# A change to a kernel

A Trainium2 kernel in raw Bass. Each change is traced through the code before it is run; then its result is given, and at the end why.

## The kernel

This version passes the check below. Parts that the changes do not touch are left out, as marked.

~~~python
import numpy as np
# ... lines 2 to 7 stand in the diff
F16 = mybir.dt.float16
BF16 = mybir.dt.bfloat16
ALU = mybir.AluOpType
ACT = mybir.ActivationFunctionType
AXX = mybir.AxisListType.X
# ... lines 13 to 15 left out
        self.sem, self.n = sem, 0
    def up(self):
        self.n += 1
        return 1
class Bank:
    def __init__(self, t, full, free):
        self.t, self.full, self.free, self.n = t, full, free, 0
    def use(self):
        self.n += 1
        return Use(self.t, self.full, self.free, self.n)
class Use:
    def __init__(self, t, full, free, n):
        self.t, self.full, self.free, self.n, self.before = t, full, free, n, n - 1
@dataclass
class Stage:
    tensor: Callable
    vector: Callable
    scalar: Callable
    gpsimd: Callable
    sync: Callable
@dataclass
class Guest:
    steps: int
    take: Callable
    tensor: Callable
    vector: Callable
    scalar: Callable
    gpsimd: Callable
# ... lines 44 to 49 stand in the diff
    ctx = ExitStack()
    with ctx:
        sem = lambda n: ctx.enter_context(nc.semaphore(n))
        NB = 48960
# ... lines 54 to 56 left out
        BK = [Bank(banks[i], sem(f"full{i}"), sem(f"free{i}")) for i in range(8)]
        top = [0]
        def place(n):
            top[0] = base + n
        def alloc(n):
            o = top[0]
            top[0] += n
            assert top[0] <= NB, top[0]
            return big[:, o:o + n]
        X = alloc(32 * 128).rearrange("p (t c) -> p t c", c=128)
# ... lines 67 to 73 left out
        WA = alloc(4096)
        WF = alloc(6400)
        WM = alloc(768)
        CT = alloc(16)
        MODS = [alloc(4 * 16).rearrange("p (k b) -> p k b", k=4) for _ in range(2)]
        GA = alloc(16 * 256).rearrange("p (b k) -> p b k", b=16)
# ... lines 80 to 101 left out
        ld_wa, ld_wf, ld_wm, ld_wi, ld_tri = (sem(f"ld_{n}") for n in ("wa", "wf", "wm", "wi", "tri"))
        ld_bias, ld_wg = sem("ld_bias"), sem("ld_wg")
        st_table = sem("st_table")
        st_gates, ld_ga, ld_gf = sem("st_gates"), sem("ld_ga"), sem("ld_gf")
        st_out = sem("st_out")
# ... lines 107 to 112 left out
        gated = sem("gated")
# ... lines 114 to 116 left out
        def fence():
# ... lines 118 to 126 left out
            def sync(e):
                for other in "pvag":
                    e.wait_ge(done[other], n)
            return Stage(meet("p"), meet("v"), meet("a"), meet("g"), sync)
        def act(e, o, i, f, bias=0.0, scale=1.0):
            return e.activation(o, i, f, bias=bias, scale=scale)
        def mm(e, o, l, r_, start, stop):
            return e.matmul(o, l, r_, start=start, stop=stop, skip_group_check=True)
        residuals = [0]
        def residual_vector(e, n, tile, y, gcol):
            if n >= 2:
                e.wait_ge(added, n - 1)
            return e.tensor_tensor(TMP[n % 2], y, GA[:, tile // 2, gcol:gcol + 128], ALU.mult)
        def residual_gpsimd(e, n, tile):
            e.tensor_tensor(X[:, tile, :], X[:, tile, :], TMP[n % 2], ALU.add).then_inc(added, 1)
# ... lines 142 to 149 left out
        def rstd_gpsimd(e, own, n, k0, signal):
            e.tensor_scalar(rs[:, k0:k0 + n], mv[:, k0:k0 + n, 1], 1e-5, None, ALU.add).then_inc(own.sem, own.up())
            e.wait_ge(own.sem, own.n)
            e.tensor_tensor(rs[:, k0:k0 + n], rs[:, k0:k0 + n], EPS[:, 0:n], ALU.pow).then_inc(signal, 1)
        def by_places(c):
# ... lines 155 to 157 left out
        class Norm:
# ... lines 159 to 169 left out
            def stats(self, e, c, i0=0, i1=4):
                if self.c0 == 0:
                    e.wait_ge(ld_x[c], 16)
                elif i0 == 0:
                    e.wait_ge(added, self.r0 - 32 + self.ready(c))
                stats_vector(e, self.ov, [X[:, self.tiles(c)[i], :] for i in range(i0, i1)], self.slot(c) + i0, mean_made if i1 == 4 else None)
            def rstd(self, e, c):
                e.wait_ge(mean_made, self.c0 + c + 1)
                rstd_gpsimd(e, self.og, 4, self.slot(c), rstd_made)
            def normed(self, e, c, i0=0, i1=4):
# ... lines 180 to 190 left out
            def turn(self, e, c):
# ... lines 192 to 198 left out
            def modulated(self, e, c, dst):
# ... lines 200 to 209 left out
            def modulated_tiles(self, e, c, dst):
# ... lines 211 to 219 left out
            def wait_made(self, e, c):
                s = self.slots["ln", c]
                e.wait_ge(s.free, s.n)
        def start_up():
            def sync(e):
# ... lines 225 to 231 left out
                for k in range(8):
                    e.dma_start(X[:, 4 * k:4 * k + 4, :], dr["x"][:, 4 * k:4 * k + 4, :]).then_inc(ld_x[k], 16)
# ... lines 234 to 236 left out
                e.dma_start(WF[:, 6144:6312], dr["wf0"][:, 6144:6312]).then_inc(ld_wg, 16)
                e.dma_start(TRI, dr["tri"]).then_inc(ld_tri, 16)
            def vector(e):
                e.wait_ge(ld_small, 16)
                e.tensor_copy(IDB, IDF)
                e.tensor_copy(IDX[:, 0:64], IDF[:, 64:128])
                e.tensor_copy(IDX[:, 64:128], IDF[:, 0:64])
                e.memset(EPS[:, 0:16], -0.5).then_inc(constants_made, 1)
            def tensor(e):
                e.wait_ge(constants_made, 1)
            return Stage(tensor, vector, nothing, tensor, sync)
        class Modulation:
# ... lines 249 to 264 left out
            def scalar(self, e):
                e.wait_ge(ld_wm, 32 * (self.k + 1))
                act(e, self.sc, CT, ACT.Silu).then_inc(silu_made, 1)
            def gate(self, e, dst, tmp, src, u):
                own = self.own
                e.tensor_scalar(tmp, src, 0.0, 2.0, ALU.is_ge, ALU.mult)
                e.tensor_scalar(dst, src, -1.0, 0.25, ALU.mult, ALU.max).then_inc(own.sem, own.up())
# ... lines 272 to 275 left out
            def vector(self, e, ug, uc):
# ... lines 277 to 285 left out
                self.gate(e, self.gr[0:16, :], self.tmp[0:16, :], ug.t[0:16, 0:256], ug).then_inc(gates_made, 1)
            def sync(self, e):
                e.wait_ge(gates_made, self.k + 1)
                e.dma_start(dr["gates"], self.gr[0:16, :]).then_inc(st_gates, 16)
                e.wait_ge(st_gates, 16 * (self.k + 1))
                e.dma_start(GA[:, :, 0:128], dr["gates"][:, 0:128].partition_broadcast(128)).then_inc(ld_ga, 16)
        def second_gates(e, k):
            e.dma_start(GA[:, :, 128:256], dr["gates"][:, 128:256].partition_broadcast(128)).then_inc(ld_gf, 16)
# ... lines 294 to 297 left out
            def tensor(e):
                m.tensor(e, ug, uc)
                e.wait_ge(ld_emb, 32)
                mm(e, ut.t[0:16, :], emb[0:32, :], oh[0:32, :], True, True).then_inc(ut.full, 1)
            def vector(e):
                m.vector(e, ug, uc)
                e.wait_ge(ut.full, ut.n)
                e.tensor_copy(gsb[0:16, :], ut.t[0:16, :]).then_inc(ut.free, 1)
            def sync(e):
                e.wait_ge(ut.free, ut.n)
                e.dma_start(dr["scratch"], gsb[0:16, :]).then_inc(st_table, 16)
                m.sync(e)
                second_gates(e, 0)
# ... lines 311 to 318 left out
        def wide_attention(layer):
            causal = layer == 0
            top[0] = base
            own_v, own_g = Own(sem(f"wide_v{layer}")), Own(sem(f"wide_g{layer}"))
# ... lines 323 to 348 left out
            p0, r0, b0, c0 = 128 * wides[0], residuals[0], 16 * wides[0], 64 * wides[0]
            wides[0] += 1
            residuals[0] += 32
            ring = BK[5:8]
            taken = [0]
            slots = {}
            hosted = not causal
            last = 128 + 2
            guests_at = 120 if causal else 112
            ahead = 2 if causal else 1
            v_at = (2, 3, 4, 7)
            def take(*key, ring=ring):
                slots[key] = ring[taken[0] % len(ring)].use()
                taken[0] += 1
# ... lines 363 to 386 left out
            norm = Norm(own_v, own_g, MODS[layer % 2], 0, slots, r0)
            def hosted_step(i, step):
                first = {1: (0, 2), 2: (2, 5), 3: (5, 8)}.get(i, (0, 0))
                for u in range(*first):
                    step(-1, -1, -1, u)
                if i >= 4:
                    for u in (2 * i - 8, 2 * i - 7):
                        step(-1, 0, 0, u)
            def fill(e, s):
                if s.before:
                    e.wait_ge(s.free, s.before)
                return s.t
            def empty(e, s):
                e.wait_ge(s.full, s.n)
                return s.t
# ... lines 402 to 465 left out
            def scores(e, p):
# ... lines 467 to 474 left out
                bank = [banks[2 * (p % 2) + i] for i in range(2)]
# ... lines 476 to 482 left out
                for qt in range(2):
                    w = 128 if causal and qt == 0 else 256
                    at = 0 if qt == 0 else width - 256
# ... lines 486 to 490 left out
            def turn(e, p):
                e.wait_ge(pair_exped, p0 + p + 1)
                for i in range(2):
                    for blk in range(width // 128):
                        at = width // 128 * i + (blk if causal else 2 * (blk % 2) + blk // 2)
# ... lines 496 to 521 left out
            def tensor_hosted(e, i):
                if i == 0:
                    e.wait_ge(ld_wa, 16 * (layer + 1))
                hosted_step(i, lambda *at: tensor_prepare(e, *at))
# ... lines 526 to 731 left out
            def exps(e, p):
# ... lines 733 to 738 left out
                for qt in range(2):
                    at = 0 if qt == 0 else width - 256
# ... lines 741 to 822 left out
            def gpsimd(e):
                if causal:
                    begun(lambda *at: gpsimd_tick(e, *at))
                for t in range(last):
                    gpsimd_tick(e, t, t // 8 + ahead, t // 8 + 1, t % 8)
                    if 0 <= t - guests_at < guest.steps:
                        guest.gpsimd(e, t - guests_at)
# ... lines 830 to 862 left out
            tail = Guest(4, lambda i: take_tick(128 + left[i], 16, 17, left[i], ring=BK[6:8]),
# ... lines 864 to 867 left out
            _, guest = yield start, tail
# ... lines 869 to 889 left out
        gated_n = [0]
        def keep_top2(e, own, src, n, E, tri, dst, w1, w2):
# ... lines 892 to 898 left out
            at = own.n
# ... lines 900 to 909 left out
        def moe(k, E, X1=None):
            pairs = k == 2
            own, own_g = Own(sem(f"moe_v{k}")), Own(sem(f"moe_g{k}"))
# ... lines 913 to 970 left out
            def take(ring, *key):
                r = rings[ring]
                slots[key] = r[taken[ring] % len(r)].use()
                taken[ring] += 1
# ... lines 975 to 992 left out
            def steps(t):
                c, u = t // nunit, t % nunit
                found = [(c + ahead, p) for p in pieces if at[p] == u and c + ahead < 8]
                if pairs and t >= 9 and u == 2 and c + ahead - 1 < 8:
                    found = [(c + ahead - 1, "spread")] + found
                return found
# ... lines 999 to 1007 left out
            def fill(e, s):
                if s.before:
                    e.wait_ge(s.free, s.before)
                return s.t
            def empty(e, s):
                e.wait_ge(s.full, s.n)
                return s.t
# ... lines 1015 to 1096 left out
            def tensor_hosted(e, i):
                if i == 0:
                    weights_in(e)
                for c, p in hosted_step(i):
                    tensor_piece(e, c, p)
# ... lines 1102 to 1290 left out
            def vector_hosted(e, i):
# ... lines 1292 to 1355 left out
            def scalar_hosted(e, i):
                for c, p in hosted_step(i):
                    scalar_piece(e, c, p)
# ... lines 1359 to 1393 left out
            def gpsimd_hosted(e, i):
                for c, p in hosted_step(i):
                    if p == "stats":
                        norm.rstd(e, c)
# ... lines 1398 to 1437 left out
            def sync_hosted(e):
                if pairs:
                    start.mem_free(e)
                    for c in range(2):
                        sync_spread(e, c)
# ... lines 1443 to 1447 left out
            own_end = Guest(3, nothing, lambda e, i: None, lambda e, i: vector_finish(e, 7, i + 1), lambda e, i: None,
                            lambda e, i: gpsimd_finish(e, 7, i + 1), own_sync) if k == 1 else None
            tail, guest = yield start, own_end
# ... lines 1451 to 1470 left out
            if guest:
# ... lines 1472 to 1475 left out
                def mem_free(e):
                    if pairs:
                        s = slots["v", 6 * nunit + 7, 0]
                        e.wait_ge(s.free, s.n)
                guest.mem_free = mem_free
            yield Stage(tensor, vector, scalar, gpsimd, sync)
        def fill(e, s):
            if s.before:
                e.wait_ge(s.free, s.before)
            return s.t
        def empty(e, s):
            e.wait_ge(s.full, s.n)
            return s.t
# ... lines 1489 to 1522 left out
        scored, maxed, negated = sem("scored"), sem("maxed"), sem("negated")
        scored_t, exped, valued, o_out = sem("scored_t"), sem("exped"), sem("valued"), sem("o_out")
# ... lines 1525 to 1598 left out
        def narrow_attention(k):
            place(stack_top)
            own, own_g = Own(sem(f"narrow_v{k}")), Own(sem(f"narrow_g{k}"))
# ... lines 1602 to 1612 left out
            else:
                w16 = WA[:, 0:384].bitcast(F16)
                W = WA[:, 384:1152]
# ... lines 1616 to 1620 left out
            lag = 8
            p0, h0, v0, o0 = pairs_n[0], negs_n[0], valued_n[0], outs_n[0]
# ... lines 1623 to 1633 left out
            r0 = residuals[0]
            residuals[0] += 32 if causal else 0
            ring = BK[5:8]
            taken = [0]
            slots = {}
            norm = Norm(own, own_g, MODS[k % 2], 2 if k == 1 else 0, slots, r0)
            last = 128 + 9
            guests_at = 126 if k == 1 else 98
            def steps(t):
# ... lines 1643 to 1652 left out
            def hosted_step(i):
# ... lines 1654 to 1666 left out
            def take(*key, ring=ring):
                slots[key] = ring[taken[0] % len(ring)].use()
                taken[0] += 1
# ... lines 1670 to 1676 left out
            def tensor_piece(e, b, p):
                if p == "turn":
                    norm.turn(e, b)
                elif p in ("qk0", "qk1"):
# ... lines 1681 to 1684 left out
                    one, two = ((Wq, Wk) if k == 1 else (Wq, Wqs) if p == "qk0" else (Wk, Wks))
# ... lines 1686 to 1756 left out
            def tensor_hosted(e, i):
                if k == 1 and i == 0:
                    e.wait_ge(ld_wi, 16)
                if k == 2 and i == 3:
                    e.wait_ge(widened, 1)
                for b, piece in hosted_step(i):
                    tensor_piece(e, b, piece)
# ... lines 1764 to 1832 left out
            def vector_piece(e, b, p):
# ... lines 1834 to 1843 left out
                elif p in ("qk0", "qk1"):
# ... lines 1845 to 1851 left out
                    e.tensor_tensor(RT, bk, tab[:, 512 * qk:512 * qk + 512], ALU.mult).then_inc(s.free, 1)
# ... lines 1853 to 1872 left out
            def vector_post(e, step, b):
# ... lines 1874 to 1899 left out
                elif step == "d" and not causal:
                    for qt in range(2):
# ... lines 1902 to 1904 left out
                        e.tensor_scalar(Z[qt], Z[qt], mv[:, i, 0:1], rs[:, i:i + 1], ALU.subtract, ALU.mult).then_inc(z_normed, 1)
            def vector_hosted(e, i):
                if i == 0:
                    if k == 1:
                        e.wait_ge(ld_wi, 16)
                        e.tensor_scalar(bqs, bq, 8.0 ** -0.5, None, ALU.mult).then_inc(bias_scaled, 1)
                    else:
                        e.wait_ge(ld_wa, 64)
                        e.tensor_copy(W, w16).then_inc(widened, 1)
# ... lines 1914 to 1947 left out
            def scalar_hosted(e, i):
                for b, piece in hosted_step(i):
                    if b == 0 and piece == "qk0" and k == 1:
                        start.mem_free(e)
                        e.wait_ge(bias_scaled, 1)
                    scalar_piece(e, b, piece)
            def scalar_post(e, step, b):
                if step == "a":
# ... lines 1956 to 1960 left out
                    act(e, OTB[b % 2], bk[:, 0:256], ACT.Copy).then_inc(s.free, 1)
            def scalar(e):
                for t in range(last):
                    p = t - lag
                    if 0 <= p < 128:
# ... lines 1966 to 1969 left out
                        act(e, PT[p % 4][:, :, 0:width], two[:, :, 0:width], ACT.Exp).then_inc(exped, 1)
                    for g in value_at(t):
                        if g % 2 == 1:
# ... lines 1973 to 1977 left out
                            act(e, OV[b % 2][:, (g // 2) % 2, :], banks[4], ACT.Copy).then_inc(o_out, 1)
                    for h in neg(t):
# ... lines 1980 to 1983 left out
                        act(e, NT[h % 2], bk, ACT.Copy).then_inc(s.free, 1)
# ... lines 1985 to 1992 left out
            def negated_maxima(e, h):
                if causal:
                    e.wait_ge(both_maxed, h + 1)
                else:
                    e.wait_ge(maxed, p0 + 4 * h + 4)
# ... lines 1998 to 2003 left out
            def gpsimd_piece(e, b, p):
                if p == "stats1":
                    norm.rstd(e, b)
                elif p == "split":
                    parts.gpsimd(e, b)
            def gpsimd_hosted(e, i):
                for b, piece in hosted_step(i):
                    gpsimd_piece(e, b, piece)
            def gpsimd_post(e, step, b):
                for qt in range(2):
# ... lines 2014 to 2021 left out
                    elif step == "d" and not causal:
                        zb = Z[qt]
                        e.wait_ge(z_normed, n + 1)
                        e.tensor_tensor(zb, zb, LNW[:, 0:128], ALU.mult).then_inc(own_g.sem, own_g.up())
                        e.wait_ge(own_g.sem, own_g.n)
                        e.tensor_tensor(X1a[:, n, :], zb, LNW[:, 128:256], ALU.add).then_inc(x1_made, 1)
# ... lines 2028 to 2040 left out
            def sync_hosted(e):
                for b in range(2):
                    parts.out(e, b)
                    parts.back(e, b)
            def sync(e):
# ... lines 2046 to 2051 left out
                e.dma_start(WF[:, 0:dr[f"wf{k}"].shape[1]], dr[f"wf{k}"]).then_inc(ld_wf, 16)
                for b in range(2, 16):
# ... lines 2054 to 2059 left out
                    if k == 2 and b == 5:
                        e.wait_ge(gated, 32 * k)
# ... lines 2062 to 2072 left out
            own_end = Guest(4, lambda i: [take(step, b, ring=BK[6:8]) for step, b in own_tail(i) if step != "d"],
                            tail_do(tensor_post), tail_do(vector_post), tail_do(scalar_post), tail_do(gpsimd_post), nothing)
            tail, guest = yield start, own_end
# ... lines 2076 to 2079 left out
            guest.mem_free = lambda e: e.wait_ge(scored_t, p0 + 112)
            settled = [(b, b.n) for b in BK[0:5]] if k == 2 else []
            for t in range(last):
                for h in neg(t):
                    take("neg", h)
                for step, b in posts(t):
                    if step != "d":
                        take(step, b)
                for b, piece in steps(t):
                    take_piece(b, piece)
                if tail_at(t) >= 0:
                    tail.take(tail_at(t))
                if 0 <= t - guests_at < guest.steps:
                    guest.take(t - guests_at)
            yield Stage(tensor, vector, scalar, gpsimd, sync)
        def layer3_attention():
            place(20480)
            own, own_g = Own(sem("layer3_v")), Own(sem("layer3_g"))
            bi = WI[:, 512:643]
            HTF = WA.rearrange("p (i b t) -> p i b t", i=32, b=16)
            YT = X1A.rearrange("p (b t) -> p b t", b=16)
            OV = [alloc(512) for _ in range(2)]
            bqs = bqs1
# ... lines 2103 to 2109 stand in the diff
            parts = Parts(own_g, p0, 4, wait_qk)
            ring = [BK[6], BK[7], BK[5]]
            taken = [0]
            slots = {}
            norm = Norm(own, own_g, MODS[1], 0, slots, residuals[0], two_slots=True, tiles=by_places, same_order=True)
            def steps(t):
                found = [(t // 4 + ahead, p) for at, p, ahead in ((0, "qk", 3), (1, "split", 3), (2, "v", 2))
                         if at == t % 4 and t // 4 + ahead < 16]
                found += [(4 + (t - first) // 4, p) for first, p in ((2, "stats"), (3, "normed"), (5, "ln"))
                          if t >= first and (t - first) % 4 == 0 and (t - first) // 4 < 4]
                return found
            def hosted_step(i):
                found = [(c, p) for c in range(4) for p, at in (("stats", 0), ("normed", 1), ("ln", 3)) if 2 * c + at == i]
                return found + {10: [(0, "qk"), (0, "split")], 11: [(0, "v")], 12: [(1, "qk"), (1, "split")], 13: [(1, "v")],
                                14: [(2, "qk"), (2, "split")]}.get(i, [])
            def posts(t):
                return [(step, (t - late) // 2) for step, late in (("back", 7), ("a", 10), ("c", 11))
                        if t >= late and (t - late) % 2 == 0 and (t - late) // 2 < 32]
            def neg(t):
                return [(t - 3) // 2] if t >= 3 and t % 2 == 1 and (t - 3) // 2 < 32 else []
            def take(*key, ring=ring):
# ... lines 2131 to 2137 stand in the diff
                if p not in ("qk", "v"):
                    return
                if p == "qk" and g in (0, 8):
                    norm.wait_made(e, 3 if g == 0 else 7)
                s = slots[p, g]
                bk = fill(e, s)
# ... lines 2144 to 2154 left out
            def scores(e, u):
# ... lines 2156 to 2158 left out
                if u >= 1:
                    e.wait_ge(maxed, p0 + u)
# ... lines 2161 to 2169 left out
            def scores_t(e, u):
# ... lines 2171 to 2175 left out
                if u >= 1:
                    e.wait_ge(exped, p0 + u)
# ... lines 2178 to 2186 left out
            def value(e, u):
# ... lines 2188 to 2191 left out
                if half == 0 and it >= 1:
                    e.wait_ge(o_out, o0 + it)
                e.wait_ge(exped, p0 + u + 1)
# ... lines 2195 to 2205 left out
            def tensor_hosted(e, i):
                if i == 0:
                    e.wait_ge(ld_wi, 48)
                for g, p in hosted_step(i):
                    tensor_piece(e, g, p)
# ... lines 2211 to 2217 left out
            def tensor(e):
                for bank, n in settled:
                    e.wait_ge(bank.free, n)
                for t in range(last):
                    if t == 3:
                        e.wait_ge(gated, 96)
# ... lines 2224 to 2229 left out
                    for it in neg(t):
                        s = slots["neg", it]
                        e.wait_ge(negated, h0 + it + 1)
                        bk = fill(e, s)[:, 0:64].bitcast(BF16)
                        e.transpose(bk, MP[it % 2][:, 0:128], IDB).then_inc(s.full, 1)
                    for step, it in posts(t):
                        s = slots[step, it]
                        if step == "back":
                            e.wait_ge(o_out, o0 + it + 1)
                            bk = fill(e, s)
# ... lines 2240 to 2242 left out
                        elif step == "a":
                            v = slots["back", it]
                            e.wait_ge(v.free, v.n)
                            e.transpose(fill(e, s)[:, 0:128], OSN[it % 2], IDF).then_inc(s.full, 1)
                        else:
                            a = slots["a", it]
                            e.wait_ge(a.free, a.n)
                            mm(e, fill(e, s)[:, 0:128], Wo, OTB[it % 2][:, 0:128], True, True).then_inc(s.full, 1)
                    for g, p in steps(t):
# ... lines 2252 to 2259 stand in the diff
                if half == 0 and it >= 2:
                    e.wait_ge(negated, h0 + it - 1)
                m = MX[it % 2][:, 0:16].rearrange("p (e h j) -> p e h j", e=2, h=2)[:, :, half, :]
                e.tensor_reduce(m, PALL[:, 0:1024].rearrange("p (e j k) -> p e j k", e=2, j=4), AXX, ALU.max,
                                negate=True).then_inc(maxed, 1)
            def vector_piece(e, g, p):
                if p == "stats":
                    norm.stats(e, g)
                elif p == "normed":
                    norm.normed(e, g)
# ... lines 2270 to 2272 left out
                bk = empty(e, s)
                if p == "qk":
                    e.wait_ge(q_out, g + 1)
                    e.tensor_scalar(QKB[g % 2][:, 256:512], bk[:, 256:512], bi[:, 1:2], None, ALU.add).then_inc(s.free, 1)
# ... lines 2277 to 2283 left out
            def vector_post(e, step, it):
# ... lines 2285 to 2290 left out
                elif step == "c":
                    s = slots[step, it]
                    bk = empty(e, s)
                    e.scalar_tensor_tensor(out=YT[:, :, 8 * it:8 * it + 8],
                                           in0=bk[:, 0:128].rearrange("p (b t) -> p b t", b=16), scalar=bi[:, 2:3],
                                           in1=GT.unsqueeze(2).to_broadcast([128, 16, 8]),
                                           op0=ALU.add, op1=ALU.mult).then_inc(s.free, 1)
            def vector_hosted(e, i):
                if i == 0:
                    e.wait_ge(ld_wi, 48)
                    e.tensor_scalar(bqs, bi[:, 0:1], 8.0 ** -0.5, None, ALU.mult).then_inc(bias_scaled, 1)
                    ones_vector(e)
                for g, p in hosted_step(i):
                    vector_piece(e, g, p)
            def vector_y(e, c):
                s = slots["y", c]
                bk = empty(e, s)
                xs = X[:, 8 * (c % 4):8 * (c % 4) + 8, :].rearrange("p (i h) c -> p i h c", h=2)[:, :, c // 4, :]
                e.tensor_tensor(xs, xs, bk[:, :].rearrange("p (i c) -> p i c", i=4), ALU.add).then_inc(s.free, 1)
            def vector(e):
                pads_vector(e, True)
                for t in range(last):
                    if t < 64:
                        rowmax(e, t)
                    if t:
                        for step, it in posts(t - 1):
                            vector_post(e, step, it)
                        for g, p in steps(t - 1):
# ... lines 2319 to 2326 stand in the diff
                if p == "ln":
                    turned_back(e, g)
                if p != "qk":
                    return
                s = slots[p, g]
                bk = empty(e, s)
# ... lines 2333 to 2335 left out
            def scalar_hosted(e, i):
                for g, p in hosted_step(i):
                    if g == 0 and p == "qk":
                        start.mem_free(e)
                        e.wait_ge(bias_scaled, 1)
                    scalar_piece(e, g, p)
            def scalar(e):
                for t in range(last):
                    u = t - lag
                    if 0 <= u < 64:
# ... lines 2346 to 2348 left out
                        act(e, PT[u % 4], PALL[:, 1024:2048].rearrange("p (e x) -> p e x", e=2), ACT.Exp).then_inc(exped, 1)
                    for it in neg(t):
                        s = slots["neg", it]
                        bk = empty(e, s)[:, 0:64].bitcast(BF16)
                        if it >= 2:
                            e.wait_ge(scored_t, p0 + 2 * (it - 1))
                        act(e, NT[it % 2][:, 0:128], bk, ACT.Copy).then_inc(s.free, 1)
                    for u in values_at(t)[1:]:
# ... lines 2357 to 2361 left out
                        act(e, OV[it % 2], banks[4], ACT.Copy).then_inc(o_out, 1)
                    for step, it in posts(t):
                        if step == "a":
                            s = slots["a", it]
                            bk = empty(e, s)
                            if it >= 2:
                                v = slots["c", it - 2]
                                e.wait_ge(v.full, v.n)
# ... lines 2370 to 2375 stand in the diff
                elif p == "stats":
                    norm.rstd(e, g)
            def gpsimd_hosted(e, i):
                for g, p in hosted_step(i):
                    gpsimd_piece(e, g, p)
            def gpsimd(e):
                e.wait_ge(pads_made, 3)
                for t in range(last):
                    if t >= 2 and t % 2 == 0 and t // 2 - 1 < 32:
                        it = t // 2 - 1
                        e.wait_ge(maxed, p0 + 2 * it + 2)
                        if it >= 2:
                            s = slots["neg", it - 2]
                            e.wait_ge(s.full, s.n)
                        n = MP[it % 2][:, 0:128].rearrange("p (e x) -> p e x", e=2)[:, :, 0:16]
# ... lines 2391 to 2396 stand in the diff
                parts.out(e, 1)
                e.wait_ge(summed, 64)
                parts.back(e, 1)
                parts.out(e, 2)
            def sync(e):
                for g in range(3, 16):
                    parts.out(e, g)
                    parts.back(e, g - 1)
                    if g == 6:
                        e.wait_ge(gated, 96)
# ... lines 2407 to 2415 stand in the diff
                for it in neg(t):
                    take("neg", it)
                for step, it in posts(t):
                    take(step, it)
                for g, p in steps(t):
                    if p in ("qk", "v", "ln"):
# ... lines 2422 to 2550 stand in the diff
            e.dma_start(WI, dr["wi"]).then_inc(ld_wi, 16)
            e.dma_start(CT, dr["c1"]).then_inc(ld_wm, 16)
            e.dma_start(WM, dr["wmod1"]).then_inc(ld_wm, 16)
# ... lines 2554 to 2564 stand in the diff
        ends = [next(part) for part in parts]
# ... lines 2566 to 2573 stand in the diff
            for part in plan:
                part.sync(e)
        @block.tensor
        def _(e):
            for part in plan:
                part.tensor(e)
        @block.vector
        def _(e):
            for part in plan:
                part.vector(e)
        @block.scalar
        def _(e):
            for part in plan:
                part.scalar(e)
        @block.gpsimd
        def _(e):
            for part in plan:
# ... lines 2591 to 2658 left out
    up = lambda w: w.transpose(2, 0, 1).reshape(128, -1)
# ... lines 2660 to 2703 left out
~~~

## The check

Each version is built for the chip and then run in the instruction-level simulator with its race detector on. The run must end, and the outputs must be finite and agree with the reference within bounds. A version can fail by a data race, a semaphore race, a deadlock, NaN or inf, wrong values, a read of memory that it has not written, or a refusal by the build. The simulator fills memory that was never written with NaN and refuses most reads of bytes that still belong to an earlier tile. The race detector takes semaphore waits and drains, with what follows from them, as order. Queue order serves between TensorE's matmuls and transposes, except in the row-tile case below; on another engine it does not order a compute instruction's write after an earlier compute instruction's read, whatever the distance. It also counts as data races, when nothing orders them, two engines on one PSUM bank and 32-partition quadrant, reads included; two matmuls from different row tiles of one tiling mode into one bank and quadrant; and two Pool instructions in which different Q7 cores both read or both write the same 16 partitions, the cores being counted from each operand's start partition. A wait on an engine's compute instruction covers its earlier compute instructions. Most reads of SBUF or PSUM bytes last written under another tensor's name are refused, padding included.

## Change 1, to the kernel above

~~~diff
--- before.py
+++ after.py
@@ -2,6 +2,7 @@
 import concourse.bass as bass
 from concourse import mybir
 from contextlib import ExitStack
+from itertools import cycle
 from dataclasses import dataclass
 from typing import Callable
 F32 = mybir.dt.float32
@@ -44,6 +45,8 @@
     sync: Callable
     ht_free: Callable = None
     mem_free: Callable = None
+    x_ready: Callable = None
+    bank: Callable = None
 def nothing(e):
     return None
 def program(nc, dr, out, stages=STAGES):
@@ -2103,7 +2106,7 @@
             bias_scaled, q_out = sem("bias_scaled3"), sem("q_out3")
             Wq, Wk, Wv, Wo = (WI[:, 128 * i:128 * i + 128] for i in range(4))
             p0, h0, v0, o0 = pairs_n[0], negs_n[0], valued_n[0], outs_n[0]
-            lag, last = 4, 64 + 13
+            lag, last, guests_at = 4, 64 + 13, 44
             def wait_qk(e, g):
                 s = slots["qk", g]
                 e.wait_ge(s.free, s.n)
@@ -2131,7 +2134,7 @@
                 slots[key] = ring[taken[0] % len(ring)].use()
                 taken[0] += 1
             def y_at(t):
-                return [(t - 46) // 3] if t >= 46 and (t - 46) % 3 == 0 and (t - 46) // 3 < 4 else []
+                return [(t - 44) // 6] if t >= 44 and (t - 44) % 6 == 0 and (t - 44) // 6 < 4 else []
             def tensor_piece(e, g, p):
                 if p == "ln":
                     norm.turn(e, g)
@@ -2252,8 +2255,8 @@
                         tensor_piece(e, g, p)
                     for c in y_at(t):
                         tensor_y(e, c)
-                for c in range(4, 8):
-                    tensor_y(e, c)
+                    if 0 <= t - guests_at < guest.steps:
+                        guest.tensor(e, t - guests_at)
             def rowmax(e, u):
                 it, half = u // 2, u % 2
                 e.wait_ge(scored, p0 + u + 1)
@@ -2319,8 +2322,8 @@
                             vector_piece(e, g, p)
                         for c in y_at(t - 1):
                             vector_y(e, c)
-                for c in range(4, 8):
-                    vector_y(e, c)
+                        if 0 <= t - 1 - guests_at < guest.steps:
+                            guest.vector(e, t - 1 - guests_at)
             def turned_back(e, c):
                 norm.modulated_tiles(e, c, lambda i: HTF[:, 16 * (c // 4):16 * (c // 4) + 16, by_places(c)[i] // 2, :])
             def scalar_piece(e, g, p):
@@ -2370,6 +2373,8 @@
                             act(e, OTB[it % 2][:, 0:128], bk[:, 0:128], ACT.Copy).then_inc(s.free, 1)
                     for g, p in steps(t):
                         scalar_piece(e, g, p)
+                    if 0 <= t - guests_at < guest.steps:
+                        guest.scalar(e, t - guests_at)
             def gpsimd_piece(e, g, p):
                 if p == "split":
                     parts.gpsimd(e, g)
@@ -2391,6 +2396,8 @@
                         negate(e, own_g, MX[it % 2][:, 0:16].rearrange("p (e j) -> p e j", e=2), n.rearrange("p e (j a) -> p e j a", a=2))
                     for g, p in steps(t):
                         gpsimd_piece(e, g, p)
+                    if 0 <= t - guests_at < guest.steps:
+                        guest.gpsimd(e, t - guests_at)
             def sync_hosted(e):
                 parts.out(e, 0)
                 parts.back(e, 0)
@@ -2407,9 +2414,23 @@
                         second_gates(e, 3)
                         e.dma_start(WF[:, 0:dr["wf3"].shape[1]], dr["wf3"]).then_inc(ld_wf, 16)
                 parts.back(e, 15)
+                guest.sync(e)
             start = Guest(15, lambda i: [take(p, g, ring=BK[6:8]) for g, p in hosted_step(i) if p in ("qk", "v", "ln")],
                           tensor_hosted, vector_hosted, scalar_hosted, gpsimd_hosted, sync_hosted)
-            yield start, None
+            own_end = Guest(4, lambda i: take("y", 4 + i, ring=BK[5:8]), lambda e, i: tensor_y(e, 4 + i), lambda e, i: vector_y(e, 4 + i),
+                            lambda e, i: None, lambda e, i: None, nothing)
+            _, guest = yield start, own_end
+            def x_ready(e, c):
+                s = slots["y", c]
+                e.wait_ge(s.free, s.n)
+            def mem_free(e):
+                e.wait_ge(maxed, p0 + 64)
+                e.wait_ge(exped, p0 + 64)
+                e.wait_ge(o_out, o0 + 32)
+            def bank():
+                taken[0] += 1
+                return ring[(taken[0] - 1) % 3].use()
+            guest.x_ready, guest.mem_free, guest.bank = x_ready, mem_free, bank
             settled = [(b, b.n) for b in BK[0:4]]
             taken[0] = 0
             for t in range(last):
@@ -2422,129 +2443,170 @@
                         take(p, g)
                 for c in y_at(t):
                     take("y", c)
-            for c in range(4, 8):
-                take("y", c)
+                if 0 <= t - guests_at < guest.steps:
+                    guest.take(t - guests_at)
             yield Stage(tensor, vector, scalar, gpsimd, sync)
         def layer3_mix():
-            place(0)
             own, own_g = Own(sem("mix_v")), Own(sem("mix_g"))
             WR, WK, WV = (WF[:, 128 * i:128 * i + 128] for i in range(3))
-            mu = WF[:, 384:386]
-            om = alloc(2)
-            HP = [alloc(514).rearrange("p (b t) -> p b t", b=2) for _ in range(2)]
-            XR, XK, KA, RR = ([alloc(512) for _ in range(2)] for _ in range(4))
-            mix_made, squared, padded = sem("mix_made"), sem("squared"), sem("padded")
-            r0, d0 = residuals[0], gated_n[0]
-            residuals[0] += 32
-            gated_n[0] += 32
+            mu, om = WF[:, 384:386], WF[:, 386:388]
+            WR1, WR0, WK1, WK0 = (WF[:, 512 + 128 * i:640 + 128 * i] for i in range(4))
+            HP = [WF[:, 1024 + 516 * i:1540 + 516 * i].rearrange("p (i t) -> p i t", i=4) for i in range(4)]
+            KA = [WF[:, 3088 + 512 * i:3600 + 512 * i] for i in range(2)]
+            RR = [WF[:, 4112 + 512 * i:4624 + 512 * i] for i in range(2)]
+            squared, opened, padded, shares_made, folded = (sem(n) for n in ("squared", "opened", "padded", "shares_made", "folded"))
+            weighted, mixed = sem("weighted"), sem("mixed")
+            r0 = residuals[0]
             slots = {}
-            m_n, b_n = [0], [0]
-            norm = Norm(own, own_g, MODS[1], 2, slots, r0, two_slots=True)
-            v2 = lambda a: a.rearrange("p (b t) -> p b t", b=2)
-            def take_b(*key):
-                slots[key] = BK[b_n[0] % 6].use()
-                b_n[0] += 1
+            norm = Norm(own, own_g, MODS[1], 2, slots, r0, two_slots=True, tiles=by_places, same_order=True)
+            v4 = lambda a: a.rearrange("p (i c) -> p i c", i=4)
+            def places_of(a, c):
+                return a[:, 8 * (c % 4):8 * (c % 4) + 8, :].rearrange("p (i h) c -> p i h c", h=2)[:, :, c // 4, :]
+            def hosted_step(i):
+                pieces = (("stats", 0), ("rstd", 1), ("normed", 2), ("ln", 4), ("key", 6), ("gate", 8), ("val", 10), ("add", 11))
+                return [(c, p) for c in range(4) for p, at in pieces if 6 * c + at == i]
+            def steps(t):
+                return [(c, p) for late, p in ((0, "stats"), (0, "rstd"), (1, "ln"), (2, "val"), (2, "add"), (0, "normed"), (1, "key"), (1, "gate"))
+                        for c in (4 + t - late,) if 4 <= c < 8]
+            def take(c, p, bank):
+                if p in ("ln", "key", "gate", "val"):
+                    slots[p, c] = bank()
+            def tensor_piece(e, c, p):
+                if p == "ln":
+                    norm.turn(e, c)
+                if p not in ("key", "gate", "val"):
+                    return
+                s = slots[p, c]
+                if p == "val":
+                    e.wait_ge(squared, c + 1)
+                    bk = fill(e, s)
+                    for i in range(4):
+                        x = mm(e, bk[:, 128 * i:128 * i + 128], KA[c % 2][:, 128 * i:128 * i + 128], WV, True, True)
+                    x.then_inc(s.full, 1)
+                    return
+                if c == 0 and p == "key":
+                    e.wait_ge(folded, 4)
+                norm.wait_made(e, c)
+                bk, h = fill(e, s), HP[c % 4]
+                if p == "key":
+                    if c == 0:
+                        e.wait_ge(padded, 1)
+                    else:
+                        e.wait_ge(opened, max(0, c - 3) + 1)
+                    mm(e, v4(bk), WK1, h[:, :, 1:129], True, False)
+                    mm(e, v4(bk), WK0, h[:, :, 0:128], False, True).then_inc(s.full, 1)
+                else:
+                    for i in range(4):
+                        mm(e, bk[:, 128 * i:128 * i + 128], h[:, i, 1:129], WR1, True, False)
+                        x = mm(e, bk[:, 128 * i:128 * i + 128], h[:, i, 0:128], WR0, False, True)
+                    x.then_inc(s.full, 1)
+            def vector_piece(e, c, p, ready):
+                if p == "stats":
+                    ready(e, c)
+                    norm.stats(e, c)
+                elif p == "normed":
+                    norm.normed(e, c)
+                elif p == "val":
+                    s, g = slots["val", c], slots["gate", c]
+                    e.wait_ge(g.free, g.n)
+                    bk = empty(e, s)
+                    e.tensor_tensor(RR[c % 2], RR[c % 2], bk[:, :], ALU.mult).then_inc(s.free, 1)
+            def scalar_piece(e, c, p):
+                if p == "ln":
+                    norm.modulated_tiles(e, c, lambda i: HP[c % 4][:, i, 1:129])
+                elif p == "key":
+                    s = slots["key", c]
+                    bk = empty(e, s)
+                    if c >= 2:
+                        v = slots["val", c - 2]
+                        e.wait_ge(v.full, v.n)
+                    act(e, KA[c % 2], bk[:, :], ACT.Relu).then_inc(s.free, 1)
+                    e.wait_ge(s.free, s.n)
+                    act(e, KA[c % 2], KA[c % 2], ACT.Square).then_inc(squared, 1)
+                elif p == "gate":
+                    s = slots["gate", c]
+                    bk = empty(e, s)
+                    if c >= 2:
+                        e.wait_ge(mixed, c - 1)
+                    act(e, RR[c % 2], bk[:, :], ACT.Sigmoid).then_inc(s.free, 1)
+                    if c < 4:
+                        act(e, HP[c][:, :, 0:1], HP[c][:, :, 128:129], ACT.Copy).then_inc(opened, 1)
+            def gpsimd_piece(e, c, p):
+                if p == "rstd":
+                    norm.rstd(e, c)
+                elif p == "add":
+                    s, r, xs = slots["val", c], v4(RR[c % 2]), places_of(X, c)
+                    if c == 0:
+                        e.wait_ge(ld_gf, 64)
+                    e.wait_ge(s.free, s.n)
+                    e.tensor_tensor(r, r, GA[:, 4 * (c % 4):4 * (c % 4) + 4, 128:256], ALU.mult).then_inc(weighted, 1)
+                    e.wait_ge(weighted, c + 1)
+                    e.tensor_tensor(xs, xs, r, ALU.add).then_inc(mixed, 1)
+            def store(e, c):
+                e.wait_ge(mixed, c + 1)
+                e.dma_start(places_of(out, c), places_of(X, c)).then_inc(st_out, 16)
+            def tensor_hosted(e, i):
+                for c, p in hosted_step(i):
+                    tensor_piece(e, c, p)
+            def vector_hosted(e, i):
+                if i == 0:
+                    e.wait_ge(ld_wf, 64)
+                    e.tensor_scalar(om, mu, -1.0, 1.0, ALU.mult, ALU.add).then_inc(shares_made, 1)
+                    for h in HP:
+                        x = e.memset(h[:, :, 0:1], 0.0)
+                    x.then_inc(padded, 1)
+                for c, p in hosted_step(i):
+                    vector_piece(e, c, p, start.x_ready)
+            def scalar_hosted(e, i):
+                for c, p in hosted_step(i):
+                    scalar_piece(e, c, p)
+            def gpsimd_hosted(e, i):
+                for c, p in hosted_step(i):
+                    gpsimd_piece(e, c, p)
+                if i == 1:
+                    e.wait_ge(shares_made, 1)
+                    for j, W, one, rest in ((0, WR, WR1, WR0), (1, WK, WK1, WK0)):
+                        e.tensor_scalar(one, W, mu[:, j:j + 1], None, ALU.mult).then_inc(folded, 1)
+                        e.tensor_scalar(rest, W, om[:, j:j + 1], None, ALU.mult).then_inc(folded, 1)
+            def sync_hosted(e):
+                for c in range(4):
+                    store(e, c)
             def tensor(e):
-                e.wait_ge(ld_wf, 64)
-                for t in range(12):
-                    c = t - 4
-                    if 0 <= c < 8:
-                        s = slots["val", c]
-                        e.wait_ge(squared, c + 1)
-                        bk = fill(e, s)
-                        for i in range(4):
-                            x = mm(e, bk[:, 128 * i:128 * i + 128], KA[c % 2][:, 128 * i:128 * i + 128], WV, True, True)
-                        x.then_inc(s.full, 1)
-                    c = t - 3
-                    if 0 <= c < 8:
-                        s = slots["key", c]
-                        e.wait_ge(mix_made, 2 * c + 1)
-                        mm(e, fill(e, s)[:, :], WK, XK[c % 2], True, True).then_inc(s.full, 1)
-                        s = slots["gate", c]
-                        e.wait_ge(mix_made, 2 * c + 2)
-                        bk = fill(e, s)
-                        for i in range(4):
-                            x = mm(e, bk[:, 128 * i:128 * i + 128], XR[c % 2][:, 128 * i:128 * i + 128], WR, True, True)
-                        x.then_inc(s.full, 1)
-                    c = t - 1
-                    if 0 <= c < 8:
-                        norm.turn(e, c)
+                for t in range(6):
+                    if t < 4:
+                        tail.tensor(e, t)
+                    if t == 0:
+                        start.mem_free(e)
+                    for c, p in steps(t):
+                        tensor_piece(e, c, p)
             def vector(e):
-                e.wait_ge(ld_wf, 64)
-                e.tensor_scalar(om, mu, -1.0, 1.0, ALU.mult, ALU.add).then_inc(own.sem, own.up())
-                for i in range(2):
-                    x = e.memset(HP[i][:, :, 0:1], 0.0)
-                x.then_inc(padded, 1)
-                for t in range(12):
-                    c = t - 4
-                    if 0 <= c < 8:
-                        s, g = slots["val", c], slots["gate", c]
-                        e.wait_ge(g.free, g.n)
-                        bk = empty(e, s)
-                        e.tensor_tensor(RR[c % 2], RR[c % 2], bk[:, :], ALU.mult).then_inc(s.free, 1)
-                        e.wait_ge(s.free, s.n)
-                        for i in range(4):
-                            n = r0 + 4 * c + i
-                            residual_vector(e, n, 4 * c + i, RR[c % 2][:, 128 * i:128 * i + 128], 128).then_inc(gated, 1)
-                    c = t - 1
-                    if 0 <= c < 8:
-                        norm.normed(e, c)
-                    c = t - 2
-                    if 0 <= c < 8:
-                        norm.wait_made(e, c)
-                        if c >= 2:
-                            s = slots["val", c - 2]
-                            e.wait_ge(s.full, s.n)
-                        for j, D in ((1, XK), (0, XR)):
-                            e.tensor_scalar(v2(D[c % 2]), HP[c % 2][:, :, 0:256], om[:, j:j + 1], None, ALU.mult).then_inc(own.sem, own.up())
-                            e.wait_ge(own.sem, own.n)
-                            e.scalar_tensor_tensor(out=v2(D[c % 2]), in0=HP[c % 2][:, :, 1:257], scalar=mu[:, j:j + 1],
-                                                   in1=v2(D[c % 2]), op0=ALU.mult, op1=ALU.add).then_inc(mix_made, 1)
-                    if t < 8:
-                        norm.stats(e, t)
+                for t in range(6):
+                    if t < 4:
+                        tail.vector(e, t)
+                    for c, p in steps(t):
+                        vector_piece(e, c, p, start.x_ready)
             def scalar(e):
-                e.wait_ge(padded, 1)
-                for t in range(12):
-                    c = t - 3
-                    if 0 <= c < 8:
-                        s = slots["key", c]
-                        bk = empty(e, s)
-                        if c >= 2:
-                            v = slots["val", c - 2]
-                            e.wait_ge(v.full, v.n)
-                        act(e, KA[c % 2], bk[:, :], ACT.Relu).then_inc(s.free, 1)
-                        e.wait_ge(s.free, s.n)
-                        act(e, KA[c % 2], KA[c % 2], ACT.Square).then_inc(squared, 1)
-                        s = slots["gate", c]
-                        bk = empty(e, s)
-                        if c >= 2:
-                            e.wait_ge(gated, d0 + 4 * (c - 1))
-                        act(e, RR[c % 2], bk[:, :], ACT.Sigmoid).then_inc(s.free, 1)
-                    c = t - 1
-                    if 0 <= c < 8:
-                        if c >= 2:
-                            e.wait_ge(mix_made, 2 * (c - 1))
-                        norm.modulated(e, c, lambda n: HP[c % 2][:, n, 1:257])
+                for t in range(6):
+                    for c, p in steps(t):
+                        scalar_piece(e, c, p)
             def gpsimd(e):
-                for t in range(12):
-                    c = t - 4
-                    if 0 <= c < 8:
-                        for i in range(4):
-                            e.wait_ge(gated, d0 + 4 * c + i + 1)
-                            residual_gpsimd(e, r0 + 4 * c + i, 4 * c + i)
-                    if t < 8:
-                        norm.rstd(e, t)
-            yield None, None
-            for t in range(12):
-                if 0 <= t - 4 < 8:
-                    take_b("val", t - 4)
-                if 0 <= t - 3 < 8:
-                    take_b("key", t - 3)
-                    take_b("gate", t - 3)
-                if 0 <= t - 1 < 8:
-                    slots["ln", t - 1] = BK[6 + m_n[0] % 2].use()
-                    m_n[0] += 1
-            yield Stage(tensor, vector, scalar, gpsimd, nothing)
+                for t in range(6):
+                    for c, p in steps(t):
+                        gpsimd_piece(e, c, p)
+            def sync(e):
+                for c in range(4, 8):
+                    store(e, c)
+                e.wait_ge(st_out, 128)
+            ring = cycle(BK[0:5])
+            start = Guest(30, lambda i: [take(c, p, start.bank) for c, p in hosted_step(i)],
+                          tensor_hosted, vector_hosted, scalar_hosted, gpsimd_hosted, sync_hosted)
+            tail, _ = yield start, None
+            for t in range(6):
+                if t < 4:
+                    tail.take(t)
+                for c, p in steps(t):
+                    take(c, p, lambda: next(ring).use())
+            yield Stage(tensor, vector, scalar, gpsimd, sync)
         def next_weights(e):
             e.wait_ge(st_table, 16)
             e.dma_start(WA[:, 0:4096], dr["wa1"]).then_inc(ld_wa, 16)
@@ -2554,11 +2616,6 @@
             e.dma_start(FLIP, dr["flip"]).then_inc(ld_bias, 16)
             e.dma_start(big[:, raw_at:raw_at + 6144].rearrange("p (h m) -> p h m", h=16),
                         bass.AP(dr["scratch"].tensor, 0, [[1, 128], [512, 16], [1, 384]])).then_inc(ld_bias, 16)
-        def store():
-            def sync(e):
-                e.dma_start(out, X).then_inc(st_out, 16)
-                e.wait_ge(st_out, 16)
-            return Stage(nothing, nothing, nothing, nothing, sync)
         first = first_modulation()
         parts = [wide_attention(0), moe(0, 8), wide_attention(1), narrow_attention(1),
                  moe(1, 8, X1A.rearrange("p (t c) -> p t c", c=128)), narrow_attention(2), moe(2, 16), layer3_attention(), layer3_mix()]
@@ -2566,8 +2623,7 @@
         starts, tails = [s for s, _ in ends[1:]] + [None], [None] + [t for _, t in ends]
         wide0, moe0, wide1, narrow1, moe1, narrow2, moe2, attention3, mix = (
             part.send(beside) for part, *beside in zip(parts, tails, starts))
-        plan = [start_up(), first, fence(), wide0, moe0, wide1, narrow1, moe1, narrow2, moe2, attention3, fence(), mix,
-                fence(), store()]
+        plan = [start_up(), first, fence(), wide0, moe0, wide1, narrow1, moe1, narrow2, moe2, attention3, mix]
         block = ctx.enter_context(nc.Block())
         @block.sync
         def _(e):
~~~

### Trace

1. Hunks, in order.
- Import of `cycle`; `Guest` gains `x_ready` and `bank`.
- Attention: `guests_at = 44`; `y_at` becomes 44, 50, 56, 62 for chunks 0 to 3.
- Tensor, vector, scalar and gpsimd loops call `guest.*`; y chunks 4 to 7 move into `own_end`, a four-step tail on BK[5:8].
- `guest.sync(e)` follows `parts.back(e, 15)`; `x_ready`, `mem_free` and `bank` are set on the guest.
- `layer3_mix` is rewritten: buffers inside WF, weights folded with `mu` and `om`, chunks taken `by_places`, new semaphores `opened`, `shares_made`, `folded`, `weighted`, `mixed`.
- `store()` and two fences are dropped from `plan`; stores go out chunk by chunk on `st_out`.

2. Is the hand-over between generators sound? `tails` gives mix the attention's `own_end`, and `starts` gives attention the mix `start`, a Guest of 30 steps. Attention is sent first and sets `guest.bank` before its take loop, so `take(c, p, start.bank)` has it. Guest steps run at t = 44 to 73, inside `last` = 77. On vector they run at t-1, inside the `if t:` block, up to 75. The slot dictionaries are filled before any engine body runs. Closed.

3. Does stats see finished X? Chunk 0's y is issued at t = 44, and hosted step 0 runs stats 0 after `vector_y(e, 0)` with `x_ready` waiting its `s.free`. Chunks 1, 2, 3 need stats at steps 6, 12, 18, that is t = 50, 56, 62, exactly `y_at`. Chunks 4 to 7 come from the tail at t = 0 to 3 with stats 4 to 7 in the same trips, tail first. Closed by `e.wait_ge(s.free, s.n)` in `x_ready`.

4. Do the WF pieces overlap? WR, WK, WV take 0 to 384, mu 384 to 386, om 386 to 388. The folded weights take 512 to 1024. HP takes 1024 + 4*516 = 3088, KA runs to 4112, RR to 5136; WF holds 6400. The width of `wf3` is not printed, but mu ends at 386. The first writer is vector after `e.wait_ge(ld_wf, 64)`, and sync loads wf3 after `gated` 96. Gpsimd's folding waits `shares_made`; tensor's first key waits `folded` 4, and four increments are made. The slices are SBUF and the per-partition scalars are [P,1] operands. Closed.

5. PSUM banks. Hosted pieces draw from the attention ring through `bank()`, with `Use.before` counting frees. The main stage draws from BK[0:5], after tensor runs `start.mem_free(e)` at t = 0, which waits `maxed`, `exped` and `o_out` at their last counts for PALL and banks[4]. The tail uses BK[5:8] before that wait. In the gate the four start/stop pairs of 128 columns run one after another. The Trainium skill, in the PSUM page, says a first matmul clears written-bits over the bank, not data, so finished column groups keep their values. Closed.

6. KA, RR and X. Relu for c >= 2 waits `val` c-2 full, so the matmul reading KA has ended. Sigmoid for c >= 2 waits `mixed` c-1, which follows gpsimd's add of chunk c-2. Gpsimd's multiply waits vector's `s.free`, and its add waits `weighted`. Stores wait `mixed` c+1, and the final `st_out` 128 is 8 stores of 16. GA's second half is covered by `ld_gf` 64. Closed.

7. HP columns. HP[c%4] has four runs of 129. Column 0 is zeroed for chunks 0 to 3 and must hold the last token of chunk c-4 for chunks 4 to 7. Scalar does this in gate c: `if c < 4:` then `act(e, HP[c][:, :, 0:1], HP[c][:, :, 128:129], ACT.Copy).then_inc(opened, 1)`. The copy reads column 128 and a later scalar `ln` of chunk c+4 writes columns 1 to 128. Scalar queue order alone does not cover that write after read. Is it ordered otherwise?
- turn 4 on tensor follows key 1, which waits `opened` 1, so copy 0 is done.
- turn 5 (t = 2) follows key 4 (t = 1), which waits `opened` 2.
- turn 6 (t = 3) follows key 5, which waits 3.
- turn 7 (t = 4) follows key 6 (t = 3), which waits 4.
Scalar's `ln` reads a bank filled by those turns, so the order reaches it. Tensor's own reads of HP by the earlier gate also precede the turn. The copy's write of column 0 comes after the gate bank was full, so key and gate reads of that column have ended. No race here.

8. Does each of those waits have enough increments? Tensor, for c >= 1: `e.wait_ge(opened, max(0, c - 3) + 1)`.
- c = 1, 2, 3: value 1. Copy 0 sits in gate 0 at hosted step 8, and key 1 is at step 12; met.
- c = 4: 2; c = 5: 3; c = 6: 4. Copies 1, 2, 3 sit at hosted steps 14, 20, 26; all met.
- c = 7: max(0, 4) + 1 = 5.
Increments: the copy is under `if c < 4`, so it runs for c = 0, 1, 2, 3, each adding 1, total 4.

9. Could a fifth increment come from elsewhere? `opened` is created inside `layer3_mix` and appears in one `then_inc`. The memset's increment goes to `padded`: `x.then_inc(padded, 1)`. `modulated_tiles` receives only the destination lambda, and the semaphore is not passed to it. No other `wait_ge` or increment names it, so the value stops at 4.

10. Is key 7 really issued? `steps(t)` has ("key", late 1): c = 3 + t, so t = 4 gives c = 7, in range(6). In that trip tensor runs turn 7, val 6, then key 7, where `wait_made` is met by scalar's ln 7 and `fill` by earlier frees. The wait for 5 is then never met.

11. Consequences. Scalar waits for the full of key 7, vector's val 7 waits gate 7's free, and gpsimd's add 7 waits val 7, so `mixed` stays at 7. Sync's `store(e, 7)` waits `mixed` 8, and `st_out` 128 is never reached. No engine can raise `opened`, so the run ends stuck.

12. Remaining places. Vector's memsets and `om` run in hosted step 0, before folding in step 1. `padded` is waited only for key 0; later tensor reads follow in queue after that wait, and scalar's copies follow through the gate's full. Norm's `added` wait uses r0 - 32 + ready(c); with no residuals added by attention this cannot exceed what earlier layers made if ready is at most 32, whose body is left out. Nothing found.

13. Weighing. No earlier race, overlap or unwritten read was found in the printed lines. The short count on `opened` is met on every schedule: tensor waits for 5 where only 4 increments exist. The forecast is a hang at key of chunk 7, near the end of the run.

Verdict before the run: it deadlocks (chance of passing: 3 in 100).

### Result

The version deadlocked.

~~~text
DeadlockException: Deadlock detected!
simulate(): machine quiescent with 15 timeline(s) still parked — deadlock:
  Core 0: PE is stuck at I-25304 (Matmult, kernel.py:137): opened (Sem241) is 4 and must be >= 5. Everything found on this core that adds to it has run; ACT I-43058 (Activation, kernel.py:135) is the last in program order.
  Core 0: ACT is stuck at I-43107 (EventSemaphore, just before kernel.py:135): full3 (Sem106) is 138 and must be >= 139. PE I-25305 (Matmult, kernel.py:137) would add 1, but comes 1 instruction after I-25304, where PE is stuck.
  Core 0: SP is stuck at I-1375 (DMACopy, kernel.py:2547): mixed (Sem246) is 7 and must be >= 8. PL I-46040 (TensorTensor, kernel.py:2544) would add 1, but comes 1 instruction after I-46038, where PL is stuck.
  Core 0: DVE is stuck at I-36016 (EventSemaphore, just before kernel.py:2513): free4 (Sem109) is 66 and must be >= 67. ACT I-43113 (Activation, kernel.py:135) would add 1, but comes 4 instructions after I-43107, where ACT is stuck.
  Core 0: PL is stuck at I-46038 (TensorTensor, kernel.py:2542): free0 (Sem101) is 136 and must be >= 137. DVE I-36017 (TensorTensor, kernel.py:2513) would add 1, but comes 1 instruction after I-36016, wher
~~~

## Trying a fix

Step 8 found it: PE I-25304, key 7's first matmul, needs `opened` at 5 and has 4. ACT (`full3`), DVE (`free4`), PL (`free0`) and SP (`mixed`) wait behind it; PL's line is cut. The repair caps the count at 4, and keys 1 to 6 keep their counts.

~~~diff
--- before.py
+++ after.py
@@ -2493,5 +2493,5 @@
                         e.wait_ge(padded, 1)
                     else:
-                        e.wait_ge(opened, max(0, c - 3) + 1)
+                        e.wait_ge(opened, min(max(0, c - 3) + 1, 4))
                     mm(e, v4(bk), WK1, h[:, :, 1:129], True, False)
                     mm(e, v4(bk), WK0, h[:, :, 0:128], False, True).then_inc(s.full, 1)
~~~

Key 7 then waits for 4, which copy 3 supplies and which also covers the column 0 that it reads in HP[3]. Turns 4 to 7 still follow the waits for 1, 2, 3 and 4, so the order before scalar's `ln` writes stays. The other counts for chunk 7, `squared` 8, `mixed` 8 and `st_out` 128, match their increments. The risk is a wrong value or a race that the hang hid, in left-out lines such as the width of wf3. Chance of passing: 88 in 100.

The patched version passed the check.

The run confirms that 4 increments are enough for key 7 and that no second fault shows behind the hang; the patched version was not run on a chip. The cap cures the fault: `opened` reaches 4 after the copy of chunk 3, the one that key 7 reads. Keys 1 to 6 keep their counts, so no overlap and no part of the change is given up. No other printed wait needs mending.

## Why change 1 failed

The rule that decides this comes from the code and the message: a semaphore that only rises cannot satisfy a wait above the total that its increments add. Before the change no such count existed: column 0 of each HP was zeroed once under `padded`, and each chunk held whole rows of 256 tokens, so no column had to be carried over. A chip would hang too, since the code holds no fifth increment; this was not run there.

The trace in hindsight. The forecast was right, and steps 8 to 10 decided it. The message also bears out step 11's stops.

Step 2 is false in one number: it says the vector's guest steps run "up to 75". The condition `0 <= t - 1 - guests_at < guest.steps` with 44 and 30 ends at t = 74, still inside `last` = 77, so the conclusion stands. Step 5 is too wide where it says that the tail uses BK[5:8] "before that wait": only `tail.tensor(e, 0)` stands before `start.mem_free(e)`, and the tail's other three steps follow it, which does not change the conclusion.

Step 12 leaves Norm's `added` wait open because the body of `ready` is left out. The failing run got past that wait for all chunks, as only chunk 7's last pieces were missing, and the patched version ran to its end and passed.

To carry over. Where a wait's count is computed from a loop index, add up the semaphore's increments over the whole program and compare the sum with the largest count that the expression reaches, which here comes at the last chunk.
